# A change to a kernel

A Trainium2 kernel in raw Bass. Each change is traced through the code before it is run; then its result is given, and at the end why.

## The inputs

From the reference program:

~~~python
kernel_name = 'mk_vit_tower_cls_d2_tok_img256_r4_2bd8d9'
~~~

The reference program's inputs, by name, type and shape:

~~~text
x: float32 [4, 64, 64, 64]
cls_tok: float32 [1, 1, 64]
L0_tok_norm_w: float32 [64]
L0_tok_norm_b: float32 [64]
L0_tok_fc_w: float32 [1, 64]
L0_tok_fc_b: float32 [1]
L0_attn_Wqkv: float32 [64, 1536]
L0_attn_bqkv: float32 [1536]
L0_attn_W0: float32 [512, 64]
L0_attn_b0: float32 [64]
L0_ffn_ln1_w: float32 [64]
L0_ffn_ln2_w: float32 [64]
L0_ffn_wq: float32 [64, 64]
L0_ffn_wk: float32 [32, 64]
L0_ffn_wv: float32 [32, 64]
L0_ffn_wo: float32 [64, 64]
L0_ffn_router_w: float32 [8, 64]
L0_ffn_w1: float32 [8, 170, 64]
L0_ffn_w2: float32 [8, 64, 170]
L0_ffn_w3: float32 [8, 170, 64]
L1_attn_eig_vals: float32 [24]
L1_attn_eig_vecs: float32 [512, 24]
L1_attn_m_u: float32 [64, 64, 3]
L1_attn_m_phi: float32 [1536, 64]
L1_attn_m_y: float32 [64, 2, 64]
L1_ffn_w1s: float32 [255, 64]
L1_ffn_b1s: float32 [255]
L1_ffn_w2s: float32 [255, 64, 64]
L1_ffn_b2s: float32 [255, 64]
~~~

## The kernel

This version passes the check below. Parts that the changes do not touch are left out, as marked.

~~~python
from contextlib import ExitStack
import numpy as np
import concourse.bass as bass
from concourse import mybir
ALU = mybir.AluOpType
ACT = mybir.ActivationFunctionType
AX = mybir.AxisListType
F32 = mybir.dt.float32
I32 = mybir.dt.int32
U32 = mybir.dt.uint32
BF16 = mybir.dt.bfloat16
B, D, N = 4, 64, 2049
# ... lines 13 to 16 left out
def shape_constants():
    p = np.arange(128)
    eye = np.eye(128)
    mean64 = (p[:, None] // 64 == p[None, :] // 64) / 64.0
    ones32 = (p[:, None] // 32 == p[None, :] // 32) * 1.0
    before = (p[:, None] < p[None, :]) * 1.0
# ... lines 23 to 31 left out
        self.eng, self.sem, self.n = eng, sem, 0
# ... lines 33 to 36 left out
class Room:
# ... lines 38 to 43 left out
    def sb(self, name, shape, dt=F32):
        return self.ctx.enter_context(self.nc.sbuf_tensor(f"{self.stage}_{name}", shape, dt))
    def ps(self, name, shape, dt=F32):
        return self.ctx.enter_context(self.nc.psum_tensor(f"{self.stage}_{name}", shape, dt))
    def sem(self, name):
        self.sems.append(self.nc.alloc_semaphore(f"{self.stage}_{name}"))
        return self.sems[-1]
def stage_select(nc, x, cls_tok, norm_w, norm_b, fc_w, fc_b, consts, h_out, padded):
    NB = NTOK // 128
    with ExitStack() as ctx:
# ... lines 54 to 59 left out
        C = r.sb("C", [128, 8 * 128])
        vec = r.sb("vec", [128, 8])
        G = r.sb("G", [128, 2])
        S = r.sb("S", [128, 128])
# ... lines 64 to 77 left out
        T = r.sb("T", [128, 1], I32)
# ... lines 79 to 93 left out
        loaded = r.sem("loaded")
# ... lines 95 to 116 left out
        stored = r.sem("stored")
# ... lines 118 to 126 left out
        NCH = 2 * NTOK // 512
        flat = lambda t: t[:, :, :].rearrange("p g n -> p (g n)")
        NLOAD = 16 * (4 + 1 + 10)
        with nc.Block() as block:
# ... lines 131 to 237 left out
            def _(dve):
# ... lines 239 to 322 left out
                for k in range(2 * NB):
                    if k + 1 < 2 * NB:
                        one_hot(dve, nc.vector, 0, k + 1)
                    off = dve.value_load(OFF[0:1, 2 * NB + k:2 * NB + k + 1], min_val=0, max_val=2 * N)
                    dve.wait_ge(packed[1], k + 1)
                    if k >= 1:
                        dve.wait_ge(placed[1], k)
# ... lines 330 to 336 stand in the diff
    AHEAD = 3
    HALVES = [(0, 6), (6, NC)]
    with ExitStack() as ctx:
        r = Room(nc, ctx, name)
        T = [r.sb(f"T{k}", [128, WN]) for k in range(1 + len(kinds))]
        SQ = r.sb("SQ", [128, 3, CH])
        R = r.sb("R", [128, WN])
        mean = r.sb("mean", [128, 128])
        w = r.sb("w", [128, 2])
        eps = r.sb("eps", [128, len(kinds)])
        pS = r.ps("pS", [128, 8, 512])
        loaded = [r.sem(f"loaded{j}") for j in range(PARTS)]
        small_loaded = r.sem("small_loaded")
# ... lines 350 to 355 left out
        scaled = r.sem("scaled")
        stored = r.sem("stored")
        NL = 1 + 2 * len(weights)
        steps = [(k, c) for k in range(len(kinds)) for c in range(NC)]
        order = []
        for k, kind in enumerate(kinds):
            for c in range(NC):
                if kind == "ln":
                    order += [("mean", k, j) for j in range(AHEAD)] if c == 0 else []
                    order += [("mean", k, c + AHEAD)] if c + AHEAD < NC else []
                order.append(("var", k, c))
        number = {what: n + 1 for n, what in enumerate(order)}
        slot = lambda n: pS[:, (n - 1) % 8, 0:CH]
        cut = lambda c: slice(CH * c, CH * c + CH)
        cols = [(PW * j, min(PW * (j + 1), 2 * N)) for j in range(PARTS)]
        def wait_input(eng, s):
            k, c = steps[s]
            if k > 0:
                eng.wait_ge(scaled, s - NC + 1)
            elif c % 2 == 0:
                eng.wait_ge(loaded[c // 2], 32)
        with nc.Block() as block:
            @block.sync
            def _(sp):
                for j, (c0, c1) in enumerate(cols):
                    for side in range(2):
                        sp.dma_start(T[0][64 * side:64 * side + 64, c0:c1], h_in[:, 2 * side * N + c0:2 * side * N + c1]).then_inc(loaded[j], 16)
                    if j == 0:
                        sp.dma_start(mean[:, :], consts[:, 128 * MEAN64:128 * MEAN64 + 128]).then_inc(small_loaded, 16)
# ... lines 385 to 397 stand in the diff
                pe.wait_ge(padded, 1)
                for n, (what, k, c) in enumerate(order):
                    if n >= 8:
                        was, wk, wc = order[n - 8]
                        pe.wait_ge(centred if was == "mean" else log_out, NC * wk + wc + 1)
                    if what == "mean":
                        wait_input(pe, NC * k + c)
                        nc.tensor.matmul(slot(n + 1), mean[:, :], T[k][:, cut(c)], start=True, stop=True).then_inc(summed, 1)
                    else:
                        pe.wait_ge(squared, NC * k + c + 1)
# ... lines 408 to 413 stand in the diff
                    src = T[k]
                    if kinds[k] == "ln":
                        pool.wait_ge(centred, s + 1)
                        src = T[k + 1]
                    if c >= 3:
                        pool.wait_ge(summed, number["var", k, c - 3])
                    elif k > 0:
                        pool.wait_ge(summed, number["var", k - 1, NC - 1])
                    nc.gpsimd.tensor_tensor(SQ[:, c % 3, :], src[:, cut(c)], src[:, cut(c)], ALU.mult).then_inc(squared, 1)
            @block.scalar
            def _(act):
                act.wait_ge(padded, 1)
                for k in range(len(kinds)):
                    for c0, c1 in HALVES:
                        for c in range(c0, c1):
                            if k > 0:
                                act.wait_ge(scaled, NC * (k - 1) + c + 1)
                            n = number["var", k, c]
                            act.wait_ge(summed, n)
                            nc.scalar.activation(R[:, cut(c)], slot(n), ACT.Ln, bias=eps[:, k:k + 1]).then_inc(log_out, 1)
                        for c in range(c0, c1):
                            act.wait_ge(log_out, NC * k + c + 1)
                            nc.scalar.activation(R[:, cut(c)], R[:, cut(c)], ACT.Exp, scale=-0.5).then_inc(inverted, 1)
            @block.vector
            def _(dve):
                for k, kind in enumerate(kinds):
                    nc.vector.memset(eps[:, k:k + 1], LN_EPS if kind == "ln" else RMS_EPS)
                nc.vector.memset(T[0][:, 2 * N:WN], 1.0).then_inc(padded, 1)
                dve.wait_ge(small_loaded, 16 * NL)
# ... lines 443 to 449 stand in the diff
                        nc.vector.scalar_tensor_tensor(out=T[k + 1][:, cut(c)], in0=T[k][:, cut(c)], scalar=w[:, j:j + 1],
                                                       in1=R[:, cut(c)], op0=ALU.mult, op1=ALU.mult).then_inc(scaled, 1)
                for s, (k, c) in enumerate(steps):
                    wait_input(dve, s)
                    if kinds[k] == "ln":
                        n = number["mean", k, c]
                        dve.wait_ge(summed, n)
                        nc.vector.tensor_tensor(T[k + 1][:, cut(c)], T[k][:, cut(c)], slot(n), ALU.subtract).then_inc(centred, 1)
                    if c + 1 in (NC, HALVES[0][1] + AHEAD):
                        c0, c1 = HALVES[0] if c + 1 < NC else HALVES[1]
                        for t in range(s - c + c0, s - c + c1):
                            finish(t)
def stage_attn(nc, h_in, xn, wqkv, bqkv, w0, b0, consts, h_out):
    HEADS, HP = 8, 4
    M3 = N // 3
    TT, NT = 121, 17
# ... lines 466 to 469 left out
    MH = (M3 + 1) // 2
    SPANS = ((0, MH), (MH, M3 - MH))
    NTURN = B * HP
    with ExitStack() as ctx:
# ... lines 474 to 498 left out
        C = r.sb("C", [128, 8 * 128])
# ... lines 500 to 514 left out
        S = {n: r.sem(n) for n in names}
# ... lines 516 to 518 left out
        eye = C[:, 128 * EYE:128 * EYE + 128]
        G = [(g, min(8, NT - g)) for g in range(0, NT, 8)]
# ... lines 521 to 557 left out
        with nc.Block() as block:
            @block.sync
            def _(sp):
# ... lines 561 to 575 left out
                def swap(turn):
# ... lines 577 to 579 left out
                    for a in range(2):
                        to, of = slice(64 * a, 64 * a + 64), slice(64 - 64 * a, 128 - 64 * a)
# ... lines 582 to 643 left out
            def _(pe):
# ... lines 645 to 689 left out
                def side(turn, j):
# ... lines 691 to 693 left out
                    if j < NVW:
                        t0, nt = GV[j]
                        for t in range(t0, t0 + nt):
                            parts = tile_parts(t)
# ... lines 698 to 734 left out
                for turn in range(NTURN):
                    b, hp, par = turn // HP, turn % HP, turn % 2
                    pe.wait_ge(S["swapped"], 64 * (turn + 1))
                    for n in range(PER):
                        t, h, ck = n // 4, n // 2 % 2, n % 2
                        slot_free("score", turn, n)
                        to = slot("score", turn, n)
# ... lines 742 to 754 left out
            def _(act):
# ... lines 756 to 765 left out
                def piece_out(turn, i, pP):
                    hp, par, c = turn % HP, turn % 2, i // 2
                    cols = slice(M3 * c, M3 * c + MH)
# ... lines 769 to 784 left out
                def side(turn, j):
# ... lines 786 to 809 left out
                def weights(turn):
# ... lines 811 to 813 left out
                for turn in range(NTURN):
                    for n in range(PER):
# ... lines 816 to 818 left out
                        to = slot("score", turn, n)
# ... lines 820 to 827 left out
            def _(dve):
# ... lines 829 to 840 left out
                def piece_half(turn, i, pP):
                    hp, par, c = turn % HP, turn % 2, i // 2
                    cols = slice(M3 * c + MH, M3 * c + M3)
# ... lines 844 to 872 left out
                def add_residual(b, j):
# ... lines 874 to 880 left out
                    for bank, (c, m, w, o) in bank_runs(t0, nt):
                        cols = slice(3 * m + c, 3 * (m + w - 1) + c + 1, 3)
# ... lines 883 to 924 left out
def stage_gqa(nc, xl, xr, wq, wk, wv, wo, rope, consts, x_out):
    T, NT, HD, H, KV = QT_T, QT_N, 16, 4, 2
# ... lines 927 to 975 left out
    with ExitStack() as ctx:
        r = Room(nc, ctx, "gqa")
        C = r.sb("C", [128, 8 * 128])
# ... lines 979 to 1012 left out
        S = {n: r.sem(n) for n in names}
        xs_loaded = [r.sem(f"xs_loaded{k}") for k in range(3)]
        xl_loaded = [r.sem(f"xl_loaded{k}") for k in range(2)]
        stored = [r.sem(f"stored{k}") for k in range(2)]
        NI, NLOAD = 5, 16 * 6
        def part(x, u):
# ... lines 1019 to 1041 left out
        with nc.Block() as block:
# ... lines 1043 to 1077 left out
            def _(pool):
                n = 0
                def first(ins):
                    nonlocal n
                    n += 1
                    ins.then_inc(S["init"], 1)
                    pool.wait_ge(S["init"], n)
# ... lines 1085 to 1102 left out
            def _(pe):
# ... lines 1104 to 1108 left out
                for kind, n, h in steps:
# ... lines 1110 to 1127 left out
                    elif kind == "maximum":
# ... lines 1129 to 1133 left out
                        to = bank("maximum", n, 0)
# ... lines 1135 to 1149 left out
                    elif kind == "scores":
# ... lines 1151 to 1155 left out
                        to = bank("scores", n, h)
# ... lines 1157 to 1313 left out
MC = MT * MK
NCHUNK = 17
NTOT = MC * NCHUNK
def stage_moe(nc, h_in, xp, f, router_w, w1, w2, w3, wd, consts, h_out):
    E, NPAIR, NG = 8, 4, 12
    NT = MK * NCHUNK
    HT = NT // 2
    SD = MC // 2
    TAIL = 170 - 128
    with ExitStack() as ctx:
        r = Room(nc, ctx, "moe")
        C = r.sb("C", [128, 8 * 128])
# ... lines 1326 to 1351 left out
        S = {n: r.sem(n) for n in names}
        wb_loaded = [r.sem(f"wb_loaded{k}") for k in range(3)]
        hx_loaded = [r.sem(f"hx_loaded{k}") for k in range(2)]
        stored = [r.sem(f"stored{k}") for k in range(2)]
# ... lines 1356 to 1363 left out
        with nc.Block() as block:
            @block.sync
            def _(sp):
# ... lines 1367 to 1372 left out
                for k, w in enumerate((w1, w3)):
                    wv = w.rearrange("(p two) h d -> two h p d", two=2)
                    cols = slice(64 * k, 64 * k + 64)
# ... lines 1376 to 1511 left out
            def _(dve):
# ... lines 1513 to 1550 left out
                def result(i):
                    dve.wait_ge(S["down_done"], 2 * NG * (i + 1))
                    dve.wait_ge(S["summed"], i + 1)
                    if i >= 2:
                        dve.wait_ge(stored[i % 2], 32 * (i // 2))
# ... lines 1556 to 1566 left out
def dft_tables():
# ... lines 1568 to 1570 left out
    angle = 2.0 * np.pi * (np.outer(t, f) % n) / n
    fwd = np.stack([np.cos(angle), -np.sin(angle)], axis=1)
    fwd[:, 1, 0] = 1.0 - 2.0 * (t % 2)
    angle = 2.0 * np.pi * (np.outer(f, t + 512) % n) / n
    inv = np.stack([np.cos(angle), -np.sin(angle)], axis=1) * (2.0 / n)
    inv[0, 0, :] = 1.0 / n
    inv[0, 1, :] = (1.0 - 2.0 * (t % 2)) / n
# ... lines 1578 to 1584 stand in the diff
    NC = B * (NW + 1)
    TAIL = N - 1
    L, NCH = 17, 121
    LEVELS = 7
    NY = L * NCH
    UW = 2 + NT * BL + 1
    WIN = [(p, o, min(512, N - o)) for p in range(NP) for o in range(0, N, 512)]
    ND = len(WIN)
    PER_FT = 4 * NP * NW + 4 * NP
# ... lines 1594 to 1620 stand in the diff
        RJ = room[:, at:at + (L + 1) * 256].rearrange("a (j k n) -> a j k n", k=2, n=128)
        at += (L + 1) * 256
        PT = room[:, at:at + 1024].rearrange("a (l r c n) -> a l r c n", l=2, r=2, c=2)
        PN = room[:, at + 1024:at + 1536].rearrange("a (r c n) -> a r c n", r=2, c=2)
        at += 1536
        Y = room[:, at:at + NP * NY].rearrange("a (j p c) -> a j p c", p=NP, c=NCH)
        at += NP * NY
        ends = room[:, at:at + 2 * NP * NCH].rearrange("a (k p c) -> a k p c", k=2, p=NP)
# ... lines 1629 to 1641 stand in the diff
        for ft in range(NFT - 1):
            for (h, q), (n0, n1) in back_at.items():
                back[2 * ft + h, q] = [(ft, n) for n in range(n0, n1)]
        for h in range(NH):
            for q in range(4):
                if h % 2 == 1 and h // 2 + 1 < NFT:
                    side.append(("forward", h // 2 + 1, q))
                side += [("inverse", ft, n) for ft, n in back.get((h, q), [])]
        side += [("inverse", NFT - 1, n) for n in range(ND - 1)]
        number = {job: i for i, job in enumerate(side)}
        def bank(*job):
            return pS[:, number[job] % 2, :]
        def taken(*job):
            i = number[job] - 2
            if i >= 0:
                kind, ft, n = side[i]
                if kind == "direct":
                    nc.tensor.wait_ge(S["direct_out"], n + 1)
                elif kind == "forward":
                    nc.tensor.wait_ge(S["folded"], B * ft + n + 1)
                else:
                    nc.tensor.wait_ge(S["added"], (ND - 1) * ft + n + 1)
        def chunks(t, off):
            return t[:, :, off:off + (NCH - 1) * L + 1:L]
        local = pP[:, 0, 0:NP * NCH].rearrange("a (p c) -> a p c", p=NP)
        pQ = pP[:, 1, :]
        def carry(d):
            return pP[:, 0, 0:2 * NP * (NCH - d)].rearrange("a (k p c) -> a k p c", k=2, p=NP)
        def full(j):
            return pA[:, j % 4, 0:NP * (NCH - 1)].rearrange("a (p c) -> a p c", p=NP)
# ... lines 1672 to 1692 stand in the diff
                    sp.wait_ge(S["y_out"], 4 * (h + 1))
                    for j in range(4):
                        sp.dma_start(by_freq[FH * h + 16 * j:FH * h + 16 * j + 16, :, :].rearrange("f c o -> c f o"),
                                     Yf[32 * j:32 * j + NC, h % 2, :, :]).then_inc(S["yd_stored"], 16)
                    sp.wait_ge(S["yd_stored"], 64 * (h + 1))
                    if h > 0:
                        sp.wait_ge(S["yt_loaded"], 16 * h)
                    if h >= 2:
                        sp.wait_ge(S["inverse"], PER_FT * (h // 2))
                    sp.dma_start(YT[FH * (h % 2):FH * (h % 2) + FH, :, :], by_freq[FH * h:FH * h + FH, :, :]).then_inc(S["yt_loaded"], 16)
                for half in range(2):
                    q = slice(64 * half, 64 * half + 64)
                    sp.dma_start(room[q, 0:NP * N], h_in[:, 2 * half * N:(2 * half + 2) * N]).then_inc(S["resid"], 16)
                sp.wait_ge(S["full_added"], L)
                for half in range(2):
                    q = slice(64 * half, 64 * half + 64)
                    sp.dma_start(h_out[:, 2 * half * N:(2 * half + 2) * N].rearrange("d (p n) -> d p n", p=NP), ACC[q, :, 0:N]).then_inc(S["stored"], 16)
# ... lines 1710 to 1731 stand in the diff
                for p in range(NP):
                    y = Y[:, :, p, 0:whole]
                    nc.gpsimd.tensor_tensor(y, y, res[:, p, 0:L * whole].rearrange("a (c j) -> a j c", j=L), ALU.add).then_inc(S["resid_added"], 1)
                    y = Y[:, 0:left, p, whole]
                    nc.gpsimd.tensor_tensor(y, y, res[:, p, L * whole:N], ALU.add).then_inc(S["resid_added"], 1)
            @block.tensor
            def _(pe):
                pe.wait_ge(S["small_loaded"], 16 * NSMALL)
# ... lines 1740 to 1746 stand in the diff
                    for i in range(4):
                        p, t = (4 * n + i) // NT, (4 * n + i) % NT
                        ins = nc.tensor.transpose(pA[:, n % 4, 128 * i:128 * i + 128], U[:, p, 2 + BL * t:2 + BL * t + BL], eye[:, :])
                    ins.then_inc(S["u_turned"], 1)
                pe.wait_ge(S["nat_out"], 2)
                for n, (p, o, w) in enumerate(WIN):
                    taken("direct", 0, n)
                    for a in range(3):
                        ins = nc.tensor.matmul(bank("direct", 0, n)[:, 0:w], tr[:, a, :], U[:, p, 2 + o - a:2 + o - a + w],
                                               start=(a == 0), stop=(a == 2))
                    ins.then_inc(S["direct"], 1)
                pe.wait_ge(S["dft_loaded"], 16)
                pe.wait_ge(S["ev_ready"], 1)
                for i in range(2):
                    for a in range(4):
                        ins = nc.tensor.matmul(pP[:, i, :], G[:, 0, 1, 128 * a:128 * a + 128], F[:, a, i, :], start=(a == 0), stop=(a == 3))
                    ins.then_inc(S["v_ready"], 1)
                def forward(ft, b):
                    half, p = b // 2, b % 2
                    if ft == 0 and b == 0:
                        pe.wait_ge(S["u_turned_out"], NP * NT // 4)
                    taken("forward", ft, b)
                    for w in range(NW):
                        for a in range(4):
                            for i in range(2):
                                nc.tensor.matmul(bank("forward", ft, b)[64 * i:64 * i + 64, NF * w:NF * w + NF], uT[:, p, 4 * w + a, 64 * half:64 * half + 64],
                                                 F[:, a, i, NF * ft:NF * ft + NF], start=(a == 0), stop=(a == 3)).then_inc(S["forward"], 1)
                def mix(h, q):
                    n = 4 * h + q
                    if n == 0:
                        pe.wait_ge(S["mphi_loaded"], 64)
                        pe.wait_ge(S["v_out"], 6)
                    else:
                        pe.wait_ge(S["a_out_act"], n)
                        pe.wait_ge(S["a_out_dve"], n)
                    for i in range(8):
                        for j in range(4):
                            o = 32 * q + 8 * j + i
                            for half in range(2):
                                nc.tensor.matmul(pA[64 * half:64 * half + 64, j, FH * i:FH * i + FH], M4[32 * j:32 * j + K, :, o % 64],
                                                 V4[32 * j:32 * j + K, 2 * (o // 64) + half, FH * h:FH * h + FH],
                                                 start=True, stop=True).then_inc(S["a_ready"], 1)
                def products(h, q):
                    n = 4 * h + q
                    if q == 0:
                        pe.wait_ge(S["a_out_act"], 4 * h + 4)
                        pe.wait_ge(S["a_out_dve"], 4 * h + 4)
                        pe.wait_ge(S["folded"], B * (h // 2 + 1))
                    if n >= 2:
                        pe.wait_ge(S["y_out"], n - 1)
                    for i in range(4):
                        for j in range(4):
                            f = 16 * j + 4 * q + i
                            nc.tensor.matmul(pP[32 * j:32 * j + NC, n % 2, 128 * i:128 * i + 128], XF[:, h // 2 % 2, FH * (h % 2) + f, :], A[:, h % 2, f, :],
                                             start=True, stop=True).then_inc(S["product"], 1)
                def inverse(ft, n):
                    if n == 0:
                        pe.wait_ge(S["inv_loaded"], 16)
                        pe.wait_ge(S["yt_loaded"], 32 * (ft + 1))
                    taken("inverse", ft, n)
                    to = bank("inverse", ft, n)
                    jobs = [(n // NW, n % NW, to[:, 0:512], 512)] if n < NP * NW else [(p, NW, to[:, 2 * p:2 * p + 2], 2) for p in range(NP)]
                    for p, w, out, width in jobs:
                        for i in range(2):
                            for half in range(2):
                                nc.tensor.matmul(out[64 * half:64 * half + 64, :], YT[:, (NW + 1) * (2 * half + p) + w, 64 * i:64 * i + 64],
                                                 G[:, ft, i, 0:width], start=(i == 0), stop=(i == 1)).then_inc(S["inverse"], 1)
                pe.wait_ge(S["tail_ready"], 1)
# ... lines 1815 to 1829 left out
                for j in range(L):
                    if j >= 1:
                        pe.wait_ge(S["local_added"], j)
                        if j >= 2:
                            nc.tensor.matmul(local, tr[:, 4, :], Y[:, j - 2, :, :], start=True, stop=False)
                        nc.tensor.matmul(local, tr[:, 3, :], Y[:, j - 1, :, :], start=(j < 2), stop=True).then_inc(S["local_ready"], 1)
                    pe.wait_ge(S["response_out"], 2 + 2 * j)
                    nc.tensor.matmul(pQ[:, 0:128], nat[:, 3, :], RJ[:, j, 0, :], start=True, stop=True)
                    nc.tensor.matmul(pQ[:, 128:256], nat[:, 4, :], RJ[:, j, 0, :], start=True, stop=True).then_inc(S["response_ready"], 1)
                for k in range(LEVELS):
                    d, now = 1 << k, k % 2
                    pe.wait_ge(S["powers_out"], k + 2)
                    if k < LEVELS - 1:
                        for i in range(4):
                            ins = nc.tensor.transpose(pS[:, 0, 128 * i:128 * i + 128], PT[:, now, i // 2, i % 2, :], eye[:, :])
                        ins.then_inc(S["powers_turned"], 1)
                    pe.wait_ge(S["ends_out"] if k == 0 else S["ends_added"], 2 if k == 0 else k)
                    for to in range(2):
                        for frm in range(2):
                            ins = nc.tensor.matmul(carry(d)[:, to, :, :], PT[:, now, to, frm, :], ends[:, frm, :, 0:NCH - d],
                                                   start=(frm == 0), stop=(frm == 1))
                    ins.then_inc(S["carried"], 1)
                    if k < LEVELS - 1:
                        pe.wait_ge(S["powers_natural"], k + 1)
# ... lines 1854 to 1857 left out
                        ins.then_inc(S["powers_squared"], 1)
                pe.wait_ge(S["ends_added"], LEVELS)
                for j in range(L):
                    if j >= 4:
                        pe.wait_ge(S["full_added"], j - 3)
                    for frm in range(2):
                        ins = nc.tensor.matmul(full(j), RJ[:, j + 1, frm, :], ends[:, frm, :, 0:NCH - 1], start=(frm == 0), stop=(frm == 1))
                    ins.then_inc(S["full_ready"], 1)
# ... lines 1866 to 1872 stand in the diff
                for half in range(2):
                    q = slice(64 * half, 64 * half + 64)
                    nc.scalar.copy(nat[q, 0:3, 64 * half:64 * half + 64], tu[q, :].rearrange("p (i a) -> p a i", a=3)).then_inc(S["nat_ready"], 1)
                    nc.scalar.copy(nat[q, 3:5, 64 * half:64 * half + 64], ty[q, :].rearrange("p (k d) -> p k d", k=2)).then_inc(S["nat_ready"], 1)
                nc.scalar.copy(ev4[:, :, :, 0:K], ev.rearrange("p a (j k) -> p a j k", j=1).to_broadcast((128, 4, 4, K))).then_inc(S["ev_ready"], 1)
                act.wait_ge(S["nat_turned"], 5)
                nc.scalar.copy(tr[:, 0:4, :], pP[:, 0, :].rearrange("p (a k) -> p a k", a=4)).then_inc(S["nat_out"], 1)
                nc.scalar.copy(tr[:, 4, :], pP[:, 1, 0:128]).then_inc(S["nat_out"], 1)
                for n in range(NP * NT // 4):
                    act.wait_ge(S["u_turned"], n + 1)
                    p, t = 4 * n // NT, 4 * n % NT
                    nc.scalar.copy(uT[:, p, t:t + 4, :], pA[:, n % 4, :].rearrange("p (i k) -> p i k", i=4)).then_inc(S["u_turned_out"], 1)
                def keep(ft, b):
                    n = B * ft + b
                    act.wait_ge(S["forward"], 32 * (n + 1))
                    if n > 0:
                        act.wait_ge(S["folded"], n)
                    nc.scalar.copy(Xs[:, 1:1 + NW, :], bank("forward", ft, b).rearrange("p (w f) -> p w f", w=NW)).then_inc(S["x_out"], 1)
                def mix_out(h, q):
                    act.wait_ge(S["a_ready"], 64 * (4 * h + q + 1))
                    if h == 1 and q == 0:
                        act.wait_ge(S["direct"], ND)
                        act.wait_ge(S["u_turned"], NP * NT // 4)
                    if h >= 2 and q == 0:
                        act.wait_ge(S["product"], 64 * (h - 1))
                    nc.scalar.copy(A[:, h % 2, :, 32 * q:32 * q + 16].rearrange("p f o -> p o f"),
                                   pA[:, 0:2, :].rearrange("p j (i f) -> p (j i) f", f=FH)).then_inc(S["a_out_act"], 1)
                def product_out(h, q):
                    n = 4 * h + q
                    act.wait_ge(S["product"], 16 * (n + 1))
                    if h >= 2 and q == 0:
                        act.wait_ge(S["yd_stored"], 64 * (h - 1))
                    nc.scalar.copy(Yf[:, h % 2, 4 * q:4 * q + 4, :], pP[:, n % 2, :].rearrange("p (f o) -> p f o", f=4)).then_inc(S["y_out"], 1)
                for b in range(B):
                    keep(0, b)
                for q in range(4):
                    mix_out(0, q)
                for h in range(NH):
                    for q in range(4):
# ... lines 1912 to 1914 left out
                        if h % 2 == 1 and h // 2 + 1 < NFT:
                            keep(h // 2 + 1, q)
                act.wait_ge(S["response_out"], 2 + 2 * L)
                for to in range(2):
                    nc.scalar.copy(PT[:, 0, to, :, :], RJ[:, L - to, :, :]).then_inc(S["powers_out"], 1)
                for k in range(LEVELS - 1):
                    act.wait_ge(S["powers_turned"], k + 1)
                    nc.scalar.copy(PN[:, :, :, :].rearrange("a r c n -> a (r c n)"), pS[:, 0, :]).then_inc(S["powers_natural"], 1)
                    act.wait_ge(S["powers_squared"], k + 1)
                    nc.scalar.copy(PT[:, (k + 1) % 2, :, :, :].rearrange("a r c n -> a (r c n)"), pQ).then_inc(S["powers_out"], 1)
            @block.vector
# ... lines 1926 to 1931 stand in the diff
                    nc.vector.tensor_copy(ACC[:, p, o:o + w], bank("direct", 0, n)[:, 0:w]).then_inc(S["direct_out"], 1)
                dve.wait_ge(S["lam_ready"], 1)
                dve.wait_ge(S["v_ready"], 2)
                dve.wait_ge(S["nat_out"], 2)
                scaled = lambda out, i, cols, sign: nc.vector.tensor_scalar(out, pP[:, i, cols], lam[:, 2:3], sign, ALU.mult, ALU.mult).then_inc(S["v_out"], 1)
                every, but_first, first = slice(0, 512), slice(1, 512), slice(0, 1)
                scaled(V4[:, 0, :], 0, every, 1.0)
                scaled(V4[:, 1, but_first], 1, but_first, -1.0)
                scaled(V4[:, 2, but_first], 1, but_first, 1.0)
                scaled(V4[:, 3, but_first], 0, but_first, 1.0)
                scaled(V4[:, 3, first], 1, first, 1.0)
                dve.wait_ge(S["tail_ready"], 1)
                dve.wait_ge(S["v_out"], 5)
                nc.vector.memset(V4[:, 1:3, 0:1], 0.0).then_inc(S["v_out"], 1)
                def fold(ft, b):
                    n = B * ft + b
                    sign = ALU.add if ft < 2 else ALU.subtract
                    dve.wait_ge(S["x_out"], n + 1)
                    if ft >= 2 and b == 0:
                        dve.wait_ge(S["product"], 128 * (ft - 1))
                    c = (NW + 1) * b
                    nc.vector.tensor_tensor(XF[:, ft % 2, :, c:c + NW].rearrange("p f w -> p w f"), Xs[:, 0:NW, :],
                                            bank("forward", ft, b).rearrange("p (w f) -> p w f", w=NW), sign)
                    ins = nc.vector.tensor_scalar(XF[:, ft % 2, :, c + NW], Xs[:, NW, :], uz[:, b:b + 1], None, sign)
                    if ft == 0:
                        ins.then_inc(S["tail_ready"], 1)
                        dve.wait_ge(S["tail_ready"], b + 2)
                        ins = nc.vector.tensor_scalar(XF[64:128, 0, 0:1, c + NW], Xs[64:128, NW, 0:1], ul[64:128, b, 1:2], None, ALU.add)
                    ins.then_inc(S["folded"], 1)
                def mix_out(h, q):
                    dve.wait_ge(S["a_ready"], 64 * (4 * h + q + 1))
                    if h == 1 and q == 0:
                        dve.wait_ge(S["u_turned"], NP * NT // 4)
                    if h >= 2 and q == 0:
                        dve.wait_ge(S["product"], 64 * (h - 1))
                    nc.vector.tensor_copy(A[:, h % 2, :, 32 * q + 16:32 * q + 32].rearrange("p f o -> p o f"),
                                          pA[:, 2:4, :].rearrange("p j (i f) -> p (j i) f", f=FH)).then_inc(S["a_out_dve"], 1)
                def add(ft, n):
                    last = n == NP * NW
                    dve.wait_ge(S["inverse"], PER_FT * ft + 4 * (n + 1) + (4 if last else 0))
                    if ft == 0 and n == 0:
                        dve.wait_ge(S["direct_out"], ND)
                    if ft > 0:
                        dve.wait_ge(S["added"], (ND - 1) * (ft - 1) + n + 1)
                    to = bank("inverse", ft, n)
                    if last:
                        a = ACC[:, :, TAIL:TAIL + 1]
                        nc.vector.tensor_tensor(a, a, to[:, 0:2 * NP].rearrange("p (k a) -> p k a", a=2)[:, :, 0:1], ALU.add).then_inc(S["added"], 1)
                    else:
                        a = ACC[:, n // NW, 512 * (n % NW):512 * (n % NW) + 512]
                        nc.vector.tensor_tensor(a, a, to, ALU.add).then_inc(S["added"], 1)
# ... lines 1983 to 1996 left out
                dve.wait_ge(S["added"], (ND - 1) * NFT)
                nc.vector.tensor_copy(RJ[:, 0, 0, :], eye[:, :]).then_inc(S["response_out"], 1)
                nc.vector.memset(RJ[:, 0, 1, :], 0.0).then_inc(S["response_out"], 1)
                nc.vector.tensor_copy(Y[:, 0, :, :], chunks(ACC, 0)).then_inc(S["local_added"], 1)
                dve.wait_ge(S["response_out"], 2)
                for j in range(L):
                    if j >= 1:
                        dve.wait_ge(S["local_ready"], j)
                        nc.vector.tensor_tensor(Y[:, j, :, :], local, chunks(ACC, j), ALU.add).then_inc(S["local_added"], 1)
                    dve.wait_ge(S["response_ready"], j + 1)
                    nc.vector.tensor_tensor(RJ[:, j + 1, 0, :], pQ[:, 0:128], RJ[:, j, 1, :], ALU.add).then_inc(S["response_out"], 1)
                    nc.vector.tensor_copy(RJ[:, j + 1, 1, :], pQ[:, 128:256]).then_inc(S["response_out"], 1)
                    dve.wait_ge(S["response_out"], 2 * j + 4)
                dve.wait_ge(S["local_added"], L)
                for k in range(2):
                    nc.vector.tensor_copy(ends[:, k, :, :], Y[:, L - 1 - k, :, :]).then_inc(S["ends_out"], 1)
                dve.wait_ge(S["ends_out"], 2)
                for k in range(LEVELS):
                    d = 1 << k
                    dve.wait_ge(S["carried"], k + 1)
                    nc.vector.tensor_tensor(ends[:, :, :, d:NCH].rearrange("a k p c -> a (k p) c"), ends[:, :, :, d:NCH].rearrange("a k p c -> a (k p) c"),
                                            carry(d).rearrange("a k p c -> a (k p) c"), ALU.add).then_inc(S["ends_added"], 1)
# ... lines 2019 to 2024 left out
                    nc.vector.tensor_tensor(chunks(ACC, j)[:, :, 1:NCH], Y[:, j, :, 1:NCH], full(j), ALU.add).then_inc(S["full_added"], 1)
# ... lines 2026 to 2036 left out
def stage_tree(nc, xn, h_in, w1s, b1s, w2s, b2s, pidx, consts, sorted_x, by_token, out):
    NT = MK * NCHUNK
    G0 = GROUPS - 1
    PBASE = [sum(2 ** (2 * j + 1) for j in range(k)) for k in range(PAIRS)]
    with ExitStack() as ctx:
        r = Room(nc, ctx, "tree")
        C = r.sb("C", [128, 8 * 128])
# ... lines 2044 to 2077 left out
        half = r.sb("half", [128, 4, 64])
# ... lines 2079 to 2092 left out
        S = {n: r.sem(n) for n in names}
        last = lambda a: a.rearrange("p (k a) -> p k a", a=1)
        NINIT, NLOAD = 9, 16 * 5
# ... lines 2096 to 2099 left out
        real = lambda c: min(MC, B * N - MC * c)
        with nc.Block() as block:
# ... lines 2102 to 2185 left out
            def _(pe):
                eye = C[:, 0:128]
                ones = C[0:MT, 128 * ONES:128 * ONES + MT]
                pe.sem_inc(S["a_ready"], 2)
# ... lines 2190 to 2297 left out
            def _(dve):
# ... lines 2299 to 2373 left out
                with dve.Fori(0, NLOOP) as i:
                    for j in range(2 * TG):
                        q = j // TG
                        n = 2 * TG * i + j
                        dve.wait_ge(S["a_ready"], n + 1 + 2)
# ... lines 2379 to 2394 left out
                        dve.wait_ge(S["pair_added"], n + 1)
                        nc.vector.tensor_tensor(yt[:, q, j % TG, :], pair[:, 0, :], pair[:, 1, :], ALU.add).then_inc(S["y_ready"], 1)
                for k, (t0, t1) in enumerate(BACK):
                    dve.wait_ge(S[f"back{k}"], 16)
                    nc.vector.tensor_tensor(GA[:, t0:t1, :], GA[:, t0:t1, :], HT[:, t0:t1, :], ALU.add).then_inc(S["o_ready"], 1)
def vit_tower(nc, a, out):
# ... lines 2401 to 2408 stand in the diff
    route_weights = scratch("route_weights", (8 * MK * NCHUNK, MT))
    real = lambda t: t[:, 0:B * N]
    c = a["consts"]
    stage_select(nc, a["x"], a["cls_tok"], a["L0_tok_norm_w"], a["L0_tok_norm_b"], a["L0_tok_fc_w"], a["L0_tok_fc_b"],
                 c, real(h0), [h1, x_mid])
    stage_norm(nc, "n0", real(h0), [real(x_att)], c, ["ln"], [])
    stage_attn(nc, real(h0), real(x_att), a["L0_attn_Wqkv"], a["L0_attn_bqkv"], a["L0_attn_W0"], a["L0_attn_b0"], c, real(h1))
    stage_norm(nc, "n1", real(h1), [real(x_ln), real(x_rms)], c, ["ln", "rms"], [a["L0_ffn_ln1_w"]])
# ... lines 2417 to 2424 stand in the diff
               sorted_x, by_token, out)
def kernel(**inputs):
    import concourse.bacc as bacc
    from concourse.bass_utils import run_bass_kernel_spmd
    nc = bacc.Bacc("TRN2", target_bir_lowering=False, num_devices=1)
    p = np.arange(128)
    arrays = {name: np.ascontiguousarray(a) for name, a in inputs.items()}
    arrays["consts"] = shape_constants()
# ... lines 2433 to 2438 left out
    out = nc.dram_tensor("out", (B * N, D), F32, kind="ExternalOutput").ap()
    vit_tower(nc, aps, out)
    result = run_bass_kernel_spmd(nc, [arrays], core_ids=[0])
    return result.results[0]["out"].reshape(B, N, D)
~~~

## The check

Each version is built for the chip and then run in the instruction-level simulator with its race detector on. The run must end, and the outputs must be finite and agree with the reference within bounds. A version can fail by a data race, a semaphore race, a deadlock, NaN or inf, wrong values, a read of memory that it has not written, or a refusal by the build. The simulator fills memory that was never written with NaN and refuses most reads of bytes that still belong to an earlier tile.

## Change 1, to the kernel above

~~~diff
--- before.py
+++ after.py
@@ -330,7 +330,7 @@
                     nc.vector.tensor_copy(HS[64:128, bass.ds(off, 128)], block_out(1, k)).then_inc(placed[1], 1)
 WN = 33 * 128
 CH = 384
-def stage_norm(nc, name, h_in, outs, consts, kinds, weights):
+def stage_norm(nc, name, h_in, outs, consts, kinds, weights, keep=None, next_loads=None, next_fills=None):
     NC = WN // CH
     PARTS = 6
     PW = 2 * CH
@@ -385,13 +385,16 @@
                         for i, wt in enumerate(weights):
                             for side in range(2):
                                 sp.dma_start(w[64 * side:64 * side + 64, i:i + 1], wt.rearrange("(p a) -> p a", a=1)).then_inc(small_loaded, 16)
+                if next_loads:
+                    next_loads(sp)
                 for k, out in enumerate(outs):
                     for j, (c0, c1) in enumerate(cols):
                         sp.wait_ge(scaled, NC * k + min(2 * j + 2, NC))
                         for side in range(2):
                             e = c1 + out.shape[1] - B * N if side == 1 and j == PARTS - 1 else c1
                             sp.dma_start(out[:, 2 * side * N + c0:2 * side * N + e], T[k + 1][64 * side:64 * side + 64, c0:e]).then_inc(stored, 16)
-                sp.wait_ge(stored, 32 * PARTS * len(outs))
+                if outs:
+                    sp.wait_ge(stored, 32 * PARTS * len(outs))
             @block.tensor
             def _(pe):
                 pe.wait_ge(small_loaded, 16 * NL)
@@ -408,6 +411,8 @@
                         nc.tensor.matmul(slot(n + 1), mean[:, :], SQ[:, c % 3, :], start=True, stop=True).then_inc(summed, 1)
             @block.gpsimd
             def _(pool):
+                if next_fills:
+                    next_fills(pool)
                 pool.wait_ge(padded, 1)
                 for s, (k, c) in enumerate(steps):
                     wait_input(pool, s)
@@ -443,7 +448,11 @@
                 def finish(s):
                     k, c = steps[s]
                     dve.wait_ge(inverted, s + 1)
-                    if kinds[k] == "ln":
+                    if keep:
+                        for to, part in keep(cut(c)):
+                            ins = nc.vector.tensor_tensor(to, T[k + 1][:, part], R[:, part], ALU.mult)
+                        ins.then_inc(scaled, 1)
+                    elif kinds[k] == "ln":
                         nc.vector.tensor_tensor(T[k + 1][:, cut(c)], T[k + 1][:, cut(c)], R[:, cut(c)], ALU.mult).then_inc(scaled, 1)
                     else:
                         j = kinds[:k].count("rms")
@@ -1578,7 +1587,7 @@
     fwd = fwd.reshape(4, 128, 1024).transpose(1, 0, 2).reshape(128, 4096)
     inv = inv.reshape(4, 128, 1024).transpose(1, 0, 2).reshape(128, 4096)
     return np.ascontiguousarray(np.concatenate([fwd, inv], axis=1).astype(np.float32))
-def stage_stu(nc, u, h_in, eig_vals, eig_vecs, m_u, m_phi, m_y, tables, by_freq, consts, h_out):
+def stage_stu(nc, h_in, eig_vals, eig_vecs, m_u, m_phi, m_y, tables, by_freq, consts, h_out):
     K, NP, NT, BL = 24, 2, 16, 128
     NW, NF = 4, 128
     NFT, NH, FH = 4, 8, 64
@@ -1594,27 +1603,68 @@
     with ExitStack() as ctx:
         r = Room(nc, ctx, "stu")
         eye = r.sb("eye", [128, 128])
-        uT = r.sb("uT", [128, NP, NT, 128])
         M4 = r.sb("M4", [128, 64, 64])
-        V4 = r.sb("V4", [128, 4, 512])
         lam = r.sb("lam", [128, 4])
         F = r.sb("F", [128, 4, 2, 512])
         G = r.sb("G", [128, NFT, 2, 512])
         ev = G[:, 0, 0, 0:4 * K].rearrange("p (a k) -> p a k", a=4)
         ev4 = G[:, 0, 1, :].rearrange("p (a j k) -> p a j k", a=4, j=4)
+        uz = r.sb("uz", [128, B])
+        A = r.sb("A", [128, 2, FH, 128])
+        tu = r.sb("tu", [128, 192])
+        ty = r.sb("ty", [128, 128])
+        nat = r.sb("nat", [128, 5, 128])
+        U = A[:, 1, :, :].rearrange("a f o -> a (f o)")[:, 0:NP * UW].rearrange("a (p n) -> a p n", p=NP)
+        names = ("tail_loaded small_loaded dft_loaded mphi_loaded inv_loaded init root lam_ready ev_ready nat_ready nat_turned nat_out u_turned u_turned_out "
+                 "v_ready v_out tail_ready direct direct_out forward x_out folded a_ready a_out_act a_out_dve product y_out yd_stored yt_loaded "
+                 "inverse added local_ready local_added response_ready response_out "
+                 "ends_out powers_out powers_turned powers_natural powers_squared carried ends_added "
+                 "full_ready full_added resid resid_added stored").split()
+        S = {n: r.sem(n) for n in names}
+        NSMALL, NEARLY, NINIT = 10, 5, 9
+        init = 0
+        def filled(pool, ins):
+            nonlocal init
+            init += 1
+            ins.then_inc(S["init"], 1)
+            pool.wait_ge(S["init"], init)
+        def early_fills(pool):
+            filled(pool, nc.gpsimd.memset(lam[:, :], 1.0))
+            filled(pool, nc.gpsimd.memset(nat[:, :, :], 0.0))
+            filled(pool, nc.gpsimd.memset(G[:, 0, 1, :], 0.0))
+            filled(pool, nc.gpsimd.memset(uz[:, :], 0.0))
+            filled(pool, nc.gpsimd.memset(U[:, :, 0:2], 0.0))
+            assert init == NEARLY
+        def early_loads(sp):
+            sp.dma_start(eye[:, :], consts[:, 0:128]).then_inc(S["small_loaded"], 16)
+            sp.wait_ge(S["init"], NEARLY)
+            for half in range(2):
+                q = slice(64 * half, 64 * half + 64)
+                sp.dma_start(tu[q, :], m_u.rearrange("o i a -> o (i a)")).then_inc(S["small_loaded"], 16)
+                sp.dma_start(ty[q, :], m_y.rearrange("o k d -> o (k d)")).then_inc(S["small_loaded"], 16)
+            sp.dma_start(ev, eig_vecs.rearrange("(a p) k -> p a k", p=128)).then_inc(S["small_loaded"], 16)
+            for j in range(4):
+                sp.dma_start(lam[32 * j:32 * j + K, 0:1], eig_vals.rearrange("(k a) -> k a", a=1)).then_inc(S["small_loaded"], 16)
+            sp.dma_start(F[:, :, :, :].rearrange("p a i f -> p (a i f)"), tables[:, 0:4096]).then_inc(S["dft_loaded"], 16)
+            for j in range(4):
+                sp.dma_start(M4[32 * j:32 * j + K, :, :], m_phi.rearrange("(k d) o -> k d o", k=K)).then_inc(S["mphi_loaded"], 16)
+        def into_u(cols):
+            parts = []
+            for p in range(NP):
+                c0, c1 = max(cols.start, N * p), min(cols.stop, N * (p + 1))
+                if c0 < c1:
+                    parts.append((U[:, p, 2 + c0 - N * p:2 + c1 - N * p], slice(c0, c1)))
+            return parts
+        stage_norm(nc, "n4", h_in, [], consts, ["ln"], [], keep=into_u, next_loads=early_loads, next_fills=early_fills)
+        uT = r.sb("uT", [128, NP, NT, 128])
+        V4 = r.sb("V4", [128, 4, 512])
         ul = r.sb("ul", [128, B, 2])
-        uz = r.sb("uz", [128, B])
         XF = r.sb("XF", [128, 2, NF, NC])
         Xs = r.sb("Xs", [128, 1 + NW, NF])
         Yf = r.sb("Yf", [128, 2, 16, 128])
         YT = r.sb("YT", [128, NC, 128])
-        A = r.sb("A", [128, 2, FH, 128])
-        tu = r.sb("tu", [128, 192])
-        ty = r.sb("ty", [128, 128])
-        nat = r.sb("nat", [128, 5, 128])
         tr = r.sb("tr", [128, 5, 128])
         ACC = r.sb("ACC", [128, NP, NY])
-        U = A[:, 1, :, :].rearrange("a f o -> a (f o)")[:, 0:NP * UW].rearrange("a (p n) -> a p n", p=NP)
         room = A[:, :, :, :].rearrange("a i f o -> a (i f o)")
         res = room[:, 0:NP * N].rearrange("a (p n) -> a p n", p=NP)
         at = NP * N
@@ -1629,13 +1679,6 @@
         pA = r.ps("pA", [128, 4, 512])
         pP = r.ps("pP", [128, 2, 512])
         pS = r.ps("pS", [128, 2, 512])
-        names = ("loaded small_loaded dft_loaded mphi_loaded inv_loaded init root lam_ready ev_ready nat_ready nat_turned nat_out u_turned u_turned_out "
-                 "v_ready v_out tail_ready direct direct_out forward x_out folded a_ready a_out_act a_out_dve product y_out yd_stored yt_loaded "
-                 "inverse added local_ready local_added response_ready response_out "
-                 "ends_out powers_out powers_turned powers_natural powers_squared carried ends_added "
-                 "full_ready full_added resid resid_added stored").split()
-        S = {n: r.sem(n) for n in names}
-        NINIT, NSMALL = 9, 12
         side = [("direct", 0, n) for n in range(ND)] + [("forward", 0, b) for b in range(B)]
         back_at = {(2, 2): (0, 1), (2, 3): (1, 4), (3, 0): (4, 6), (3, 1): (6, 8), (3, 2): (8, 9)}
         back = {}
@@ -1672,21 +1715,8 @@
         with nc.Block() as block:
             @block.sync
             def _(sp):
-                sp.dma_start(eye[:, :], consts[:, 0:128]).then_inc(S["small_loaded"], 16)
-                sp.wait_ge(S["init"], NINIT)
-                for half in range(2):
-                    q = slice(64 * half, 64 * half + 64)
-                    sp.dma_start(U[q, :, 2:2 + N], u[:, 2 * half * N:(2 * half + 2) * N].rearrange("d (p n) -> d p n", p=NP)).then_inc(S["loaded"], 16)
-                    sp.dma_start(tu[q, :], m_u.rearrange("o i a -> o (i a)")).then_inc(S["small_loaded"], 16)
-                    sp.dma_start(ty[q, :], m_y.rearrange("o k d -> o (k d)")).then_inc(S["small_loaded"], 16)
-                sp.dma_start(ev, eig_vecs.rearrange("(a p) k -> p a k", p=128)).then_inc(S["small_loaded"], 16)
-                for j in range(4):
-                    sp.dma_start(lam[32 * j:32 * j + K, 0:1], eig_vals.rearrange("(k a) -> k a", a=1)).then_inc(S["small_loaded"], 16)
-                for half in range(2):
-                    sp.dma_start(ul[64 * half:64 * half + 64, :, :], u.rearrange("d (b n) -> d b n", b=B)[:, :, TAIL - 1:TAIL + 1]).then_inc(S["small_loaded"], 16)
-                sp.dma_start(F[:, :, :, :].rearrange("p a i f -> p (a i f)"), tables[:, 0:4096]).then_inc(S["dft_loaded"], 16)
-                for j in range(4):
-                    sp.dma_start(M4[32 * j:32 * j + K, :, :], m_phi.rearrange("(k d) o -> k d o", k=K)).then_inc(S["mphi_loaded"], 16)
+                for side in range(2):
+                    sp.dma_start(ul[0:64, 2 * side:2 * side + 2, :], U[64 * side:64 * side + 64, :, 1 + TAIL:3 + TAIL]).then_inc(S["tail_loaded"], 16)
                 sp.wait_ge(S["v_ready"], 2)
                 sp.dma_start(G[:, :, :, :].rearrange("p a i f -> p (a i f)"), tables[:, 4096:8192]).then_inc(S["inv_loaded"], 16)
                 for h in range(NH):
@@ -1710,22 +1740,11 @@
                 sp.wait_ge(S["stored"], 32)
             @block.gpsimd
             def _(pool):
-                n = 0
-                def first(ins):
-                    nonlocal n
-                    n += 1
-                    ins.then_inc(S["init"], 1)
-                    pool.wait_ge(S["init"], n)
-                first(nc.gpsimd.memset(U[:, :, 0:2], 0.0))
-                first(nc.gpsimd.memset(lam[:, :], 1.0))
-                first(nc.gpsimd.memset(nat[:, :, :], 0.0))
-                first(nc.gpsimd.memset(G[:, 0, 1, :], 0.0))
-                first(nc.gpsimd.memset(uz[:, :], 0.0))
-                first(nc.gpsimd.memset(Xs[:, 0, :], 0.0))
-                first(nc.gpsimd.memset(ACC[:, :, N:NY], 0.0))
-                first(nc.gpsimd.memset(XF[:, :, :, :], 0.0))
-                first(nc.gpsimd.memset(V4[:, :, :], 0.0))
-                assert n == NINIT
+                filled(pool, nc.gpsimd.memset(Xs[:, 0, :], 0.0))
+                filled(pool, nc.gpsimd.memset(ACC[:, :, N:NY], 0.0))
+                filled(pool, nc.gpsimd.memset(XF[:, :, :, :], 0.0))
+                filled(pool, nc.gpsimd.memset(V4[:, :, :], 0.0))
+                assert init == NINIT
                 pool.wait_ge(S["resid"], 32)
                 pool.wait_ge(S["ends_out"], 2)
                 whole, left = N // L, N % L
@@ -1740,7 +1759,6 @@
                 pe.wait_ge(S["nat_ready"], 4)
                 for a in range(5):
                     nc.tensor.transpose((pP[:, 0, 128 * a:128 * a + 128] if a < 4 else pP[:, 1, 0:128]), nat[:, a, :], eye[:, :]).then_inc(S["nat_turned"], 1)
-                pe.wait_ge(S["loaded"], 32)
                 for n in range(NP * NT // 4):
                     if n >= 4:
                         pe.wait_ge(S["u_turned_out"], n - 3)
@@ -1866,7 +1884,7 @@
             @block.scalar
             def _(act):
                 act.wait_ge(S["small_loaded"], 16 * NSMALL)
-                act.wait_ge(S["init"], NINIT)
+                act.wait_ge(S["init"], NEARLY)
                 nc.scalar.activation(lam[:, 1:2], lam[:, 0:1], ACT.Sqrt).then_inc(S["root"], 1)
                 act.wait_ge(S["root"], 1)
                 nc.scalar.activation(lam[:, 2:3], lam[:, 1:2], ACT.Sqrt).then_inc(S["lam_ready"], 1)
@@ -1926,6 +1944,7 @@
             def _(dve):
                 dve.wait_ge(S["small_loaded"], 16 * NSMALL)
                 dve.wait_ge(S["init"], NINIT)
+                dve.wait_ge(S["tail_loaded"], 32)
                 nc.vector.tensor_copy(uz[0:64, :], ul[0:64, :, 1]).then_inc(S["tail_ready"], 1)
                 for n, (p, o, w) in enumerate(WIN):
                     dve.wait_ge(S["direct"], n + 1)
@@ -2401,8 +2420,8 @@
     def scratch(name, shape):
         return nc.dram_tensor(name, shape, F32).ap()
     h0, h1, h2, h3 = (scratch(f"h{k}", (D, NTOT)) for k in range(4))
-    x_att, x_ln, x_rms, x_mid, x_moe, x_stu, x_tree = (
-        scratch(n, (D, NTOT)) for n in "x_att x_ln x_rms x_mid x_moe x_stu x_tree".split())
+    x_att, x_ln, x_rms, x_mid, x_moe, x_tree = (
+        scratch(n, (D, NTOT)) for n in "x_att x_ln x_rms x_mid x_moe x_tree".split())
     by_freq = scratch("by_freq", (512, 20, 128))
     sorted_x = scratch("sorted_x", (SLOT_TILES * ST, PAYLOAD))
     by_token = scratch("by_token", (YROWS, 64))
@@ -2417,8 +2436,7 @@
     stage_gqa(nc, real(x_ln), real(x_rms), a["L0_ffn_wq"], a["L0_ffn_wk"], a["L0_ffn_wv"], a["L0_ffn_wo"], a["rope"], c, real(x_mid))
     stage_norm(nc, "n3", real(x_mid), [x_moe], c, ["rms"], [a["L0_ffn_ln2_w"]])
     stage_moe(nc, h1, x_mid, x_moe, a["L0_ffn_router_w"], a["L0_ffn_w1"], a["L0_ffn_w2"], a["L0_ffn_w3"], route_weights, c, h2)
-    stage_norm(nc, "n4", real(h2), [real(x_stu)], c, ["ln"], [])
-    stage_stu(nc, real(x_stu), real(h2), a["L1_attn_eig_vals"], a["L1_attn_eig_vecs"], a["L1_attn_m_u"], a["L1_attn_m_phi"],
+    stage_stu(nc, real(h2), a["L1_attn_eig_vals"], a["L1_attn_eig_vecs"], a["L1_attn_m_u"], a["L1_attn_m_phi"],
               a["L1_attn_m_y"], a["dft"], by_freq, c, real(h3))
     stage_norm(nc, "n5", real(h3), [x_tree], c, ["ln"], [])
     stage_tree(nc, x_tree, real(h3), a["L1_ffn_w1s"], a["L1_ffn_b1s"], a["L1_ffn_w2s"], a["L1_ffn_b2s"], a["tile_numbers"], c,
~~~

### Trace

1. The hunks, in the diff's order.
- `stage_norm` signature: gains `keep`, `next_loads` and `next_fills`.
- norm, sync: `next_loads(sp)` follows the input loads, and the `stored` wait is made conditional on `outs`.
- norm, gpsimd: `next_fills(pool)` comes first.
- norm, `finish`: with `keep`, the product is written to the given pieces of U, with `scaled` on the last piece.
- `stage_stu` signature: `u` is dropped.
- stu setup: A, tu, ty, nat, uz, U, M4, F, G, lam, eye and the semaphores are set up early, n4 runs nested, and the other buffers (uT, V4, ul, XF and so on) are allocated after it.
- Semaphore list: `loaded` becomes `tail_loaded`, and NSMALL goes from 12 to 10.
- stu, sync: the old loads are removed, and ul is now loaded from U by two DMAs.
- stu, gpsimd: only four fills remain.
- stu, PE: the `loaded` wait is removed.
- stu, ACT: the init wait drops to NEARLY.
- stu, DVE: waits for `tail_loaded` at 32.
- `vit_tower`: x_stu and the separate n4 call are removed.

2. Space during nested n4, in bytes per partition. Held by stu: eye 512, M4 16384, lam 16, F 16384, G 16384, uz 16, A 65536, tu 768, ty 512, nat 2560, in all 119072. Held by n4: T 2×16896, SQ 4608, R 16896, mean 512, w 8, eps 4, in all 55820. The sum is 174892, far below about 208 KiB. In PSUM, n4's `pS` takes eight banks, and stu's pA, pP and pS are created after n4's context has exited, so both fit.

3. Counts. `early_fills` has five `filled` calls, and `assert init == NEARLY` holds with 5. Four more fills in the stu block reach NINIT 9. `small_loaded`: eye 1, tu 2, ty 2, ev 1, lam 4, which is 10 DMAs and matches NSMALL. `tail_loaded` gets 2×16 = 32. In n4, NL is 1 with no weights, and `mean` is loaded at j == 0. SP waits on init at 5 while Pool runs its fills before any other wait, so no cycle forms there.

4. Does `keep` cover U? NC is 11 and cut(0) is 0..384, giving U[:,0,2:386]. cut(5) is 1920..2304 and straddles 2049: U[:,0,1922:2051] takes 1920..2049, and U[:,1,2:257] takes 2049..2304. cut(10) is 3840..4224, clipped at 4098, giving U[:,1,1793:2051]. UW is 2+2048+1 = 2051, and Pool fills columns 0:2, so every U column is written. The operands are SBUF fp32 on VectorE, one dtype throughout, which is legal. A straddling chunk increments `scaled` only on its second instruction, but with `outs` empty and one kind nothing waits on `scaled`.

5. What orders the U writes before stu's reads? With the `loaded` wait gone, PE's transposes rest on the end of n4's block. The block's exit code and `Room`'s cleanup are not printed. The Trainium skill says a semaphore increment on a drain signals that the engine is idle, but does not say what this builder emits at a block's end. This remains an unknown and gets no finding.

6. Does the weaker init wait expose anything? ACT needs lam, nat and G[:,0,1,:], all among the first five fills. Its write Xs[:,1:1+NW] is disjoint from Pool's Xs[:,0]. DVE still waits for NINIT before it touches ACC, XF, V4 or Xs[:,0]. PE reads V4 after `v_out` reaches 6 and XF after `folded`, both from DVE past that wait. Closed.

7. Can A[:,1] be overwritten while the ul DMAs still read U? ACT's `mix_out(1, 0)` waits for `direct` at ND = 10. PE's direct job n ≥ 2 waits for `direct_out` at n−1, which DVE issues only after `dve.wait_ge(S["tail_loaded"], 32)`. DVE's own half follows the same wait. The DMAs have landed by then.

8. Who writes ul? The removed loop ran `ul[64 * half:64 * half + 64, :, :]` for half 0 and 1, so partitions 0–127 held all four batches. The new lines are `sp.dma_start(ul[0:64, 2 * side:2 * side + 2, :], U[64 * side:64 * side + 64, :, 1 + TAIL:3 + TAIL])`. Side 0 writes ul[0:64, 0:2] from U[0:64], and side 1 writes ul[0:64, 2:4] from U[64:128]. The columns 2049:2051 are tokens 2047 and 2048, which is right. Both destinations are partitions 0–63.

9. Who reads ul? First `uz[0:64, :]` from `ul[0:64, :, 1]`, which is covered. Second, `fold` with ft == 0: `nc.vector.tensor_scalar(XF[64:128, 0, 0:1, c + NW], Xs[64:128, NW, 0:1], ul[64:128, b, 1:2], None, ALU.add)`. The diff leaves this line alone. For b = 0 it takes a per-partition scalar from ul[64:128, 0, 1], and for b = 3 from ul[64:128, 3, 1]. No printed line writes those partitions. The four remaining fills cover Xs, ACC, XF and V4, not ul, and the five early ones do not either.

10. Could the omitted lines supply ul[64:128]? The omitted DVE, ACT and PE lines lie in the scheduling parts after `fold` is defined. The earlier version filled both halves by DMA and needed no other writer, so nothing printed suggests one. The data could not be right by accident: ul is allocated after n4 has released its buffers, 24576 bytes past the early set (uT 16384, V4 8192), where n4's T[1] lay. Those bytes are either unwritten for the new tensor or leftovers of T[1].

11. Forecast. Space, counts, U coverage and the overwrite of U close; block-end ordering is unseen. The read of ul[64:128] is met on every schedule at the first `fold(0, 0)`. It should be reported as a read of memory not written or still holding an earlier tile's data. If the simulator let it through, NaN or wrong values in bin 0 of XF's upper half would follow.

Verdict before the run: it reads memory that it has not written, or goes out of bounds (chance of passing: 4 in 100).

### Result

The version read memory that it had not written, or went out of bounds.

~~~text
RuntimeError: Attempt to read data for sbuf tensor stu_ul (id: 168) accessed memory that's potentially conflicting with
  - n4_T1 (line 45, 
~~~

## Trying a fix

Steps 8 and 9 found this fault. The message's `stu_ul` is the tensor whose partitions 64–127 lost their DMA, and `n4_T1` is the released buffer that step 10 places beneath it. The message is cut after "line 45,". Both halves need both sides of U.

~~~diff
--- before.py
+++ after.py
@@ -1716,6 +1716,7 @@
             @block.sync
             def _(sp):
-                for side in range(2):
-                    sp.dma_start(ul[0:64, 2 * side:2 * side + 2, :], U[64 * side:64 * side + 64, :, 1 + TAIL:3 + TAIL]).then_inc(S["tail_loaded"], 16)
+                for half in range(2):
+                    for side in range(2):
+                        sp.dma_start(ul[64 * half:64 * half + 64, 2 * side:2 * side + 2, :], U[64 * side:64 * side + 64, :, 1 + TAIL:3 + TAIL]).then_inc(S["tail_loaded"], 16)
                 sp.wait_ge(S["v_ready"], 2)
                 sp.dma_start(G[:, :, :, :].rearrange("p a i f -> p (a i f)"), tables[:, 4096:8192]).then_inc(S["inv_loaded"], 16)
@@ -1945,5 +1946,5 @@
                 dve.wait_ge(S["small_loaded"], 16 * NSMALL)
                 dve.wait_ge(S["init"], NINIT)
-                dve.wait_ge(S["tail_loaded"], 32)
+                dve.wait_ge(S["tail_loaded"], 64)
                 nc.vector.tensor_copy(uz[0:64, :], ul[0:64, :, 1]).then_inc(S["tail_ready"], 1)
                 for n, (p, o, w) in enumerate(WIN):
~~~

Four DMAs now write four disjoint quarters of `ul`, covering all 128 partitions, and their total of 64 is what VectorE awaits before its first read. The same wait still holds off the overwrite of U through `direct_out`. No space is added. The remaining risk is a fault hidden behind the first one, chiefly the order between n4's last writes of U and the following block, which rests on code left out. A pass is likely. Chance of passing: 84 in 100.

The patched version passed the check.

The check passes, but the patched version was not run on a chip. The patch cures the fault: VectorE's read now finds all 128 partitions of `ul` loaded, and the 64 it waits for is exactly four DMAs of 16. It adds no order beyond that. The change stays whole, at the price of two more small DMAs. No second fault showed; the order at the end of n4's block still rests on left-out code.

## Why change 1 failed

The rule is the check's own: most reads of bytes that still belong to an earlier tile are refused, this one among them. Before the change the removed loads filled both halves from `u`, and `small_loaded` at 16 × 12 covered them. The patched wait must be 64: with four DMAs on one semaphore, 32 would not show that all had landed. A chip would be harmed too, by the code: the add would use whatever the upper partitions hold, giving a wrong value in bin 0 of `XF[64:128]` (not run).

The trace in hindsight. The forecast was right, and step 8 against step 9 decided it. Recounted for step 10: uT is 2×16×128×4 = 16384 bytes and V4 is 4×512×4 = 8192, so `ul` starts 24576 bytes past the early set. T[1] spans 16896 to 33792 there if allocation follows the code's order. The sums 119072, 55820 and 174892 hold, as do NSMALL 10, five early fills, NINIT 9 and U width 2051.

Step 10 misplaces some left-out lines: those of PE (1815 to 1829, 1854 to 1857) and ACT (1912 to 1914) stand before `fold` in the code, not after it. The forecast does not rest on that. The failing run settles step 10's doubt about another writer. Step 5 rests on unprinted block-exit code: the patched version passed with the race detector on, so the check found no race there, but what orders those accesses is still not shown.

To carry over. When a load is rearranged, check that every range of its destination that later instructions read, partitions and columns alike, still has a writer ordered before the read, including scalar operands in unchanged code, and recount the semaphore total for the number of DMAs.
